# A change to a kernel

A Trainium2 kernel in raw Bass. Each change is traced through the code before it is run; then its result is given, and at the end why.

## The inputs

From the reference program:

~~~python
kernel_name = 'mk_vit_tower_cls_d1_tok_img1024_r4_cc322e'
~~~

The reference program's inputs, by name, type and shape:

~~~text
x: float32 [8, 256, 256, 1]
cls_tok: float32 [1, 1, 256]
L0_tok_Wa: float32 [1024, 1]
L0_tok_ba: float32 [1]
L0_tok_Wd1: float32 [3072, 3]
L0_tok_bd1: float32 [3]
L0_tok_Wd2: float32 [12288, 3]
L0_tok_bd2: float32 [3]
L0_tok_Wd3: float32 [49152, 3]
L0_tok_bd3: float32 [3]
L0_attn_proj: float32 [16, 16, 64]
L0_attn_w_qkv: float32 [768, 256]
L0_attn_w_out: float32 [256, 256]
L0_attn_b_out: float32 [256]
L0_attn_gamma: float32 [256]
L0_attn_beta: float32 [256]
L0_attn_w1: float32 [1024, 256]
L0_attn_b1: float32 [1024]
L0_attn_w2: float32 [256, 1024]
L0_attn_b2: float32 [256]
L0_ffn_rw1: float32 [256, 1024]
L0_ffn_rb1: float32 [1024]
L0_ffn_rw2: float32 [1024, 8]
L0_ffn_rb2: float32 [8]
L0_ffn_w1: float32 [8, 256, 1024]
L0_ffn_b1: float32 [8, 1024]
L0_ffn_w2: float32 [8, 1024, 256]
L0_ffn_b2: float32 [8, 256]
~~~

## The kernel

This version passes the check below. Parts that the changes do not touch are left out, as marked.

~~~python
from contextlib import ExitStack
import concourse.bass as bass
from concourse import mybir
F32 = mybir.dt.float32
U32 = mybir.dt.uint32
I32 = mybir.dt.int32
ACT = mybir.ActivationFunctionType
ALU = mybir.AluOpType
AX_X = mybir.AxisListType.X
P = 128
B, IMG = 8, 256
D = IMG
SEQ = IMG + 1
HEADS, HD, FEAT = 16, 16, 64
PAIRS = HEADS // 2
HID = 4 * D
E = 8
KD = D // P
KH = HID // P
T = 2
EPS_LN, EPS_ATTN = 1e-5, 1e-8
TOKENS = B * SEQ
STRIPS = P // B
ROWS = IMG // STRIPS
REGION = 18 * P
MOE_TILES = (2 * TOKENS + E * (P - 1)) // P
PAY = D + 1 + E
VA = HD + 1
PW = 2 * VA
EXPERT = KD * HID + KH * D
TURNED_FIRST = 4
ROUTING_LINKS = 17
class Chain:
    def __init__(self, eng, sem):
        self.eng, self.sem, self.n, self.base = eng, sem, 0, 0
    def link(self, ins):
        self.n += 1
        ins.then_inc(self.sem, 1)
        self.eng.wait_ge(self.sem, self.base + self.n)
    def loop(self, count, links, body):
        n = self.n
        with self.eng.Fori(0, count) as it:
            self.base = it * links
            body(it)
        assert self.n - n == links, (self.n - n, links)
        self.n, self.base = n + count * links, 0
def apart(eng, passed):
    eng.sem_inc(passed, 1)
def after(eng, sem, value):
    if not isinstance(value, int) or value > 0:
        eng.wait_ge(sem, value)
def build(nc, t):
    xs_d = nc.dram_tensor("routed_rows", (E * REGION + P, PAY), F32, kind="Internal").ap()
    acc_d = nc.dram_tensor("token_sums", (TOKENS + P, D), F32, kind="Internal").ap()
    with ExitStack() as ctx:
        def sb(name, shape, dt=F32):
            return ctx.enter_context(nc.sbuf_tensor(name, shape, dt))
        def sem(name):
            return ctx.enter_context(nc.semaphore(name))
        arena = sb("arena", [P, E * EXPERT])
# ... lines 61 to 65 left out
        def cut(tensor, width):
            a = cut_at[0]
            cut_at[0] += width
            assert cut_at[0] <= tensor.shape[1], (cut_at[0], tensor.shape)
            return tensor[:, a:a + width]
        def at(tensor):
            cut_at[0] = tensor
# ... lines 73 to 76 left out
        w2T = cut(dense, KH * D).rearrange("p (k n) -> p k n", k=KH)
        rw1 = cut(dense, KD * HID).rearrange("p (k n) -> p k n", k=KD)
        projbd = cut(dense, KD * 8 * FEAT).rearrange("p (k n) -> p k n", k=KD)
        rw2 = cut(dense, KH * E).rearrange("p (k n) -> p k n", k=KH)
        at(0)
        xs = [cut(dense, PAY) for _ in range(2)]
# ... lines 83 to 85 left out
        ybias = [cut(dense, D) for _ in range(2)]
        y = [cut(dense, D) for _ in range(2)]
        at(0)
        img = cut(arena, ROWS * IMG)
        lohi = cut(arena, ROWS * IMG)
        det = {1: cut(arena, 3 * 1024)}
        app = {1: cut(arena, 1024)}
        det[2], app[2] = cut(arena, 3 * 256), cut(arena, 256)
        det[3], app[3] = cut(arena, 3 * 64), cut(arena, 64)
        wd = {2: cut(arena, 9 * 256)}
        at(16384)
        wd[1] = cut(arena, 9 * 1024)
        wd[3] = cut(arena, 9 * 64)
        wa = cut(arena, 64)
        raw_qkv = cut(arena, 6 * D).rearrange("p (m n) -> p m n", m=6)
        raw_o = cut(arena, KD * D).rearrange("p (m n) -> p m n", m=KD)
        raw_w1 = cut(arena, KH * D).rearrange("p (m n) -> p m n", m=KH)
        raw_w2 = cut(arena, KD * HID).rearrange("p (m n) -> p m n", m=KD)
        raw_cols = cut(arena, P)
        at(0)
        xn = [cut(arena, T * D).rearrange("p (t n) -> p t n", t=T) for _ in range(2)]
        xnb = [cut(arena, T * D).rearrange("p (t n) -> p t n", t=T) for _ in range(2)]
        xnT = [cut(arena, KD * IMG).rearrange("p (k n) -> p k n", k=KD) for _ in range(2)]
        qT = [cut(arena, KD * IMG).rearrange("p (k n) -> p k n", k=KD) for _ in range(2)]
        kT = [cut(arena, KD * IMG).rearrange("p (k n) -> p k n", k=KD) for _ in range(2)]
        va = [cut(arena, T * HEADS * VA).rearrange("p (t h d) -> p t h d", t=T, h=HEADS) for _ in range(2)]
        kf = [cut(arena, T * HEADS * FEAT).rearrange("p (t c n) -> p t c n", t=T, c=KD) for _ in range(2)]
        qf = [cut(arena, PAIRS * IMG).rearrange("p (m n) -> p m n", m=PAIRS) for _ in range(2)]
        lin = [cut(arena, 512) for _ in range(4)]
        kvbd = [cut(arena, PAIRS * PW).rearrange("p (m n) -> p m n", m=PAIRS) for _ in range(2)]
        att = [cut(arena, T * D).rearrange("p (t n) -> p t n", t=T) for _ in range(2)]
        attT = [cut(arena, KD * IMG).rearrange("p (k n) -> p k n", k=KD) for _ in range(2)]
        catt = cut(arena, B * D).rearrange("p (b n) -> p b n", b=B)
        c_va = cut(arena, HEADS * VA).rearrange("p (h d) -> p h d", h=HEADS)
        c_kf = cut(arena, HEADS * FEAT)
        c_kl = cut(arena, HEADS * FEAT)
        t_mv = [cut(arena, T * 2).rearrange("p (t n) -> p t n", t=T) for _ in range(2)]
        t_rstd = [cut(arena, T).rearrange("p (t n) -> p t n", t=T) for _ in range(2)]
        at(0)
        xh = [cut(dense, T * D).rearrange("p (t n) -> p t n", t=T) for _ in range(2)]
        x2 = cut(dense, T * D).rearrange("p (t n) -> p t n", t=T)
        at(KD * (3 * D + D + HID + D * KH // KD + HID))
        x1b = [cut(dense, T * D).rearrange("p (t n) -> p t n", t=T) for _ in range(2)]
        at((E - 2) * EXPERT)
        x1T = [cut(arena, KD * IMG).rearrange("p (k n) -> p k n", k=KD) for _ in range(2)]
        gT = cut(arena, KH * IMG).rearrange("p (k n) -> p k n", k=KH)
        pay = [None, cut(arena, T * PAY).rearrange("p (t n) -> p t n", t=T)]
# ... lines 133 to 141 left out
        before = cut(small, P)
# ... lines 143 to 157 left out
        neg_half = cut(small, T).rearrange("p (t n) -> p t n", t=T)
        den = cut(small, (T + 1) * HEADS).rearrange("p (t h) -> p t h", t=T + 1)
        c_xT, c_qT, c_kT = (cut(small, KD) for _ in range(3))
        c_qf, c_ql = cut(small, PAIRS), cut(small, PAIRS)
# ... lines 162 to 192 left out
        first = cut(dense, E + 1)
        owner = cut(dense, MOE_TILES)
        step = cut(dense, MOE_TILES)
        rowt = cut(dense, MOE_TILES)
        jump = cut(dense, E + 1)
        owner_i, row_i = (cut(dense, MOE_TILES).bitcast(I32) for _ in range(2))
        used_i = cut(dense, E).bitcast(I32)
        padrow = cut(dense, PAY)
        bank = [ctx.enter_context(nc.psum_tensor(f"bank{i}", [P, 512], F32)) for i in range(8)]
        psT, psL, psF, psKV, psAT = bank[0], bank[1:3], bank[3:5], bank[5], bank[6:8]
        psO, psLG, psRK = bank[6:8], bank[1], bank[2]
        psUP = [bank[3:5], bank[1:3]]
        img_loaded = [sem("img_loaded0"), sem("img_loaded1")]
        wd1_loaded = sem("wd1_loaded")
        wd2_loaded = sem("wd2_loaded")
        wd3_loaded = sem("wd3_loaded")
        wa_loaded = sem("wa_loaded")
        smalls_loaded = sem("smalls_loaded")
        first_raws_loaded = sem("first_raws_loaded")
        raw_loaded = sem("raw_loaded")
        direct_loaded = sem("direct_loaded")
        dve_passed = sem("dve_passed")
        pool_passed = sem("pool_passed")
        iota_ready = sem("iota_ready")
        consts_ready = sem("consts_ready")
        pool_step = sem("pool_step")
        dve_step = sem("dve_step")
        act_step = sem("act_step")
        dots_ready = sem("dots_ready")
        totals_ready = sem("totals_ready")
        logits_ready = sem("logits_ready")
        exps_ready = sem("exps_ready")
        image_ready = sem("image_ready")
        relaid0 = sem("relaid0")
        relaid = sem("relaid")
        wT_ps = sem("wT_ps")
        wT_sb = sem("wT_sb")
        c_norm = sem("c_norm")
        c_ps = sem("c_ps")
        c_done = sem("c_done")
        catt_moved = sem("catt_moved")
        cattT_ps = sem("cattT_ps")
        cattT_sb = sem("cattT_sb")
        c_out_ps = sem("c_out_ps")
        c_x1 = sem("c_x1")
        c_var = sem("c_var")
        c_root = sem("c_root")
        t_var = sem("t_var")
        t_root = sem("t_root")
        x_var = sem("x_var")
        x_root = sem("x_root")
        m_var = sem("m_var")
        m_root = sem("m_root")
        ln_ready = sem("ln_ready")
        xnb_ready = sem("xnb_ready")
# ... lines 248 to 310 left out
        def vector(name):
            return t[name].rearrange("(o n) -> o n", o=1)
        def each_image(ap):
            return ap.rearrange("s (o n) -> o s n", o=1).to_broadcast([B, STRIPS, ap.shape[1]])
# ... lines 315 to 333 left out
        def feature_rows(par, i):
            if i < 4:
                return kf[par][:, i // 2, i % 2, :]
            return qf[par][:, 2 * (i - 4):2 * (i - 4) + 2, :].rearrange("p m n -> p (m n)")
        def block_of(raw, m, k):
            return raw[:, m, k * P:(k + 1) * P]
# ... lines 340 to 359 left out
        def root(pool, link, n, tiles, asked, answered, count, mv=mv, rstd=rstd):
            pool.wait_ge(asked, count)
            apart(pool, pool_passed)
            link(pool.tensor_scalar(rstd[0:n, 0:tiles, :], mv[0:n, 0:tiles, 1:2], EPS_LN, None, ALU.add))
            pool.tensor_tensor(rstd[0:n, 0:tiles, :], rstd[0:n, 0:tiles, :], neg_half[0:n, 0:tiles, :], ALU.pow
                               ).then_inc(answered, 1)
        block = ctx.enter_context(nc.Block())
        @block.sync
        def _(sp):
            rows = t["x"].rearrange("b (s r) w c -> (b s) (r w c)", s=STRIPS)
            half_img = ROWS * IMG // 2
            for i in range(2):
                sp.dma_start(img[:, half_img * i:half_img * (i + 1)], rows[:, half_img * i:half_img * (i + 1)]
                             ).then_inc(img_loaded[i], 16)
            sp.dma_start(wa, each_image(t["L0_tok_Wa"].rearrange("(s n) k -> s (n k)", s=STRIPS))
                         ).then_inc(wa_loaded, 16)
            for lvl, loaded, w in ((3, wd3_loaded, t["L0_tok_Wd1"]), (2, wd2_loaded, t["L0_tok_Wd2"]),
                                   (1, wd1_loaded, t["L0_tok_Wd3"])):
                m = wd[lvl].shape[1] // 3
                for c in range(3):
                    src = w.rearrange("(c s n) k -> c s (n k)", c=3, s=STRIPS)[c]
                    sp.dma_start(wd[lvl][:, m * c:m * (c + 1)], each_image(src)).then_inc(loaded, 16)
            for i, (dst, src) in enumerate(raws):
                sp.dma_start(dst, src).then_inc(first_raws_loaded if i < 2 else raw_loaded, 16)
            sp.wait_ge(image_ready, 1)
            for b in range(B):
                for j in range(T):
                    p0 = STRIPS * b + STRIPS // T * j
                    sp.dma_start(h[:, T * b + j, :],
                                 img[p0:p0 + STRIPS // T, :].rearrange("p (r n) -> p r n", r=ROWS)
                                 ).then_inc(relaid if b else relaid0, 16)
            sp.wait_ge(att_ready, 3 * B)
            sp.dma_start(cx[0:B, 2, :], catt[0:1, :, :]).then_inc(catt_moved, 16)
            sp.wait_ge(c_x1, 1)
            sp.wait_ge(x1_ready, B)
            sp.wait_ge(catt_moved, 16)
            def load_expert(e, loaded):
                sp.dma_start(experts[:, e, 0:KD * HID].rearrange("p (k n) -> p k n", k=KD),
                             t["L0_ffn_w1"][e].rearrange("(k p) n -> p k n", p=P)).then_inc(loaded, 16)
                sp.dma_start(experts[:, e, KD * HID:EXPERT].rearrange("p (k n) -> p k n", k=KH),
                             t["L0_ffn_w2"][e].rearrange("(k p) n -> p k n", p=P)).then_inc(loaded, 16)
            for e in range(E - 2):
                load_expert(e, low_loaded)
            stored = [h1_stored0, h1_stored1]
            def store_h1(g, par):
                sp.wait_ge(h1_ready, g + 1)
                sp.dma_start(acc_d[bass.ds(g * SEQ + 1, IMG), :].rearrange("(t p) n -> p t n", p=P),
                             h[:, bass.ds(T * g, T), :]).then_inc(stored[par], 16)
            with sp.Fori(0, B // 2) as it:
                store_h1(2 * it, 0)
                store_h1(2 * it + 1, 1)
# ... lines 411 to 430 left out
            def load_rows(i, par, ahead):
                if ahead:
                    sp.wait_ge(xsT_ps, i - 1)
                    sp.wait_ge(slot_ready, i - 1)
                row = sp.value_load(row_i[0:1, bass.ds(i, 1)], min_val=0, max_val=E * REGION)
                sp.dma_start(xs[par], xs_d[bass.ds(row, P), :]).then_inc(loaded[par], 16)
# ... lines 437 to 445 left out
        def _(pool):
            chain = Chain(pool, pool_step)
            link = chain.link
            def triangle(out, op, base, fill, mult, pattern):
                return pool.affine_select(out=out, in_=out, compare_op=op, fill=fill, base=base,
                                          pattern=pattern, channel_multiplier=mult)
# ... lines 452 to 474 left out
            def residual(g, par):
                pool.wait_ge(ln_ready, g + 1)
                after(pool, x1_ready, g - 1)
                for j in range(T):
                    ins = pool.tensor_tensor(xnb[par][:, j, :], xn[par][:, j, :], bout_bc, ALU.add)
                ins.then_inc(xnb_ready, 1)
# ... lines 481 to 484 left out
            def attention_step(g, par):
                for i in range(8):
                    u = 8 * g + i
                    pool.wait_ge(f_exp, u + 1)
                    dst = feature_rows(par, i)
                    pool.tensor_tensor(dst, dst, lin[i % 4], ALU.add).then_inc(f_sum, 1)
                    if i == 4 and (not isinstance(g, int) or g + 3 < B):
                        root(pool, link, P, T, t_var, t_root, g + 4, t_mv[1 - par], t_rstd[1 - par])
                if not isinstance(g, int) or g + 1 < B:
                    residual(g + 1, 1 - par)
            attention_step(0, 0)
            def turn(it):
                attention_step(2 * it + 1, 1)
                attention_step(2 * it + 2, 0)
# ... lines 499 to 501 left out
            def affine(g, par):
                pool.wait_ge(xh_ready, g + 1)
                tiles, n, hx = (T, P, None) if not (isinstance(g, int) and g == B) else (1, B, cx)
                after(pool, xm_ready, g - 1)
                for j in range(tiles):
# ... lines 507 to 514 left out
            def scatter(g, par):
                pool.wait_ge(place_ready, g + 1)
                apart(pool, pool_passed)
                tail = isinstance(g, int) and g == B
                done = scat0 if par == 0 else scat1
                for j in range(1 if tail else T):
                    for k in range(2):
                        n = B if tail else P
                        idx = c_place[0:B, k:k + 1] if tail else place[par][:, k, j:j + 1]
                        pool.indirect_dma_start(
                            out=xs_d[:, :], out_offset=bass.IndirectOffsetOnAxis(ap=idx, axis=0),
                            in_=pay[par][0:n, j, :], in_offset=None).then_inc(done, 16)
            root(pool, link, P, T, x_var, x_root, 1)
            affine(0, 0)
            def routing_step(g, par):
                peeled = isinstance(g, int)
                if not peeled or 1 <= g <= B + 1:
                    n, tiles = (B, 1) if peeled and g - 1 == B else (P, T)
                    root(pool, link, n, tiles, m_var, m_root, 2 * g - 1)
                    root(pool, link, n, tiles, m_var, m_root, 2 * g)
                if not peeled or g + 1 <= B:
                    n, tiles = (B, 1) if peeled and g + 1 == B else (P, T)
                    root(pool, link, n, tiles, x_var, x_root, g + 2)
                    affine(g + 1, 1 - par)
                if not peeled or g >= 2:
                    scatter(g - 2, par)
            for g in range(3):
                routing_step(g, g % 2)
            def turn(it):
                routing_step(2 * it + 3, 1)
                routing_step(2 * it + 4, 0)
# ... lines 546 to 555 left out
            def add_rows(i, par, later):
                if later:
                    pool.wait_ge(rows_added, i * 16)
                pool.wait_ge(y_ready, i + 1)
                apart(pool, pool_passed)
                pool.indirect_dma_start(
                    out=acc_d[:, :], out_offset=bass.IndirectOffsetOnAxis(ap=slot_ids[par][:, 0:1], axis=0),
                    in_=y[par], in_offset=None, compute_op=ALU.add).then_inc(rows_added, 16)
# ... lines 564 to 569 left out
        def _(dve):
# ... lines 571 to 588 left out
                def band(ap):
                    return ap.rearrange("p (r c) -> p r c", c=side // 2)
# ... lines 591 to 605 left out
            for lvl, loaded, c0 in ((3, wd3_loaded, 1), (2, wd2_loaded, 4), (1, wd1_loaded, 7)):
# ... lines 607 to 609 left out
                for k in range(3):
                    ins = dve.tensor_tensor_reduce(junk[:, 0:n], det[lvl][:, :], w3[:, :, k], 1.0, 0.0, ALU.mult,
                                                   ALU.add, dots[:, c0 + k:c0 + k + 1])
                    if lvl == 1 and k == 2:
                        ins.then_inc(dots_ready, 1)
                    else:
# ... lines 616 to 636 left out
            for l, lvl in ((0, 3), (1, 2), (2, 1)):
                if lvl == 1:
                    dve.wait_ge(c_ps, 2)
                    dve.tensor_copy(c_qT, psT[:, 4:4 + KD])
                    dve.memset(c_va[0:1, :, HD:VA], 1.0)
                    dve.tensor_copy(c_va[0:1, :, 0:HD], psL[0][0:1, 0:D].rearrange("p (h d) -> p h d", h=HEADS))
                    dve.tensor_copy(c_kT, psT[:, 6:6 + KD]).then_inc(c_done, 1)
                q = app[lvl].shape[1]
# ... lines 645 to 648 left out
                def band(ap):
                    return ap.rearrange("p (r c) -> p r c", c=side)
# ... lines 651 to 664 left out
                if lvl == 1:
                    ins.then_inc(image_ready, 1)
                else:
                    link(ins)
            dve.wait_ge(c_ps, 3)
            for i in range(2):
                dve.tensor_scalar(c_kl[0:1, 512 * i:512 * i + 512], psAT[i][0:1, :], 0.0, None, ALU.max)
                dve.tensor_scalar(c_kf[0:1, 512 * i:512 * i + 512], psAT[i][0:1, :], 0.0, None, ALU.min)
            dve.tensor_scalar(c_ql, psL[1][:, 0:PAIRS], 0.0, None, ALU.max)
            dve.tensor_scalar(c_qf, psL[1][:, 0:PAIRS], 0.0, None, ALU.min).then_inc(c_done, 1)
            dve.tensor_tensor(cx[0:B, 1, :], cx[0:B, 1, :], bout_bc[0:B, :], ALU.add)
            dve.wait_ge(image_ready, 1)
            for i in range(2):
                dve.memset(va[i][:, :, :, HD:VA], 1.0)
                dve.memset(kvbd[i][:, :, :], 0.0)
            dve.wait_ge(c_done, 3)
            dve.wait_ge(act_step, 1)
            dve.tensor_tensor(c_qf, c_qf, c_ql, ALU.add)
            dve.tensor_tensor(c_kf[0:1, :], c_kf[0:1, :], c_kl[0:1, :], ALU.add).then_inc(c_done, 1)
            dve.wait_ge(c_done, 4)
            dve.wait_ge(relaid0, 16 * T)
            def token(g, j):
                return h[:, bass.ds(T * g + j, 1), :].rearrange("p o n -> p (o n)")
            def token_stats(g, par):
                after(dve, t_var, g)
                apart(dve, dve_passed)
                for j in range(T):
                    ins = dve.bn_stats(stats[:, j, :], token(g, j))
                link(ins)
                apart(dve, dve_passed)
                for j in range(T):
                    ins = dve.bn_aggr(t_mv[par][:, j, :], stats[:, j, :])
                ins.then_inc(t_var, 1)
            def norm_tokens(g, par):
                dve.wait_ge(t_root, g + 1)
                after(dve, xT_ps, g - 1)
                after(dve, xnb_ready, g - 1)
                for j in range(T):
                    ins = dve.tensor_scalar(xn[par][:, j, :], token(g, j), t_mv[par][:, j, 0:1], t_rstd[par][:, j, :],
                                            ALU.subtract, ALU.mult)
                ins.then_inc(ln_ready, 1)
            def v_rows(g, par):
                dve.wait_ge(v_ps, g + 1)
                after(dve, kv_ps, g - 1)
                dve.tensor_copy(va[par][:, :, :, 0:HD],
                                psL[1][:, :].rearrange("p (t h d) -> p t h d", t=T, h=HEADS)).then_inc(v_sb, 1)
            def x1_rows(g, par):
                dve.wait_ge(out_ps, g + 1)
                dve.wait_ge(xnb_ready, g + 1)
                dve.tensor_tensor(x1[:, bass.ds(T * g, T), :], psL[0][:, :].rearrange("p (t n) -> p t n", t=T),
                                  xnb[par][:, :, :], ALU.add).then_inc(x1_ready, 1)
            token_stats(0, 0)
            dve.wait_ge(relaid, 16 * (B - 1) * T)
            token_stats(1, 1)
            norm_tokens(0, 0)
            dve.wait_ge(ln_ready, 1)
            token_stats(2, 0)
            norm_tokens(1, 1)
            v_rows(0, 0)
            def attention_step(g, par):
                peeled = isinstance(g, int)
                def negatives(i):
                    dve.wait_ge(f_ps, 8 * g + i + 1)
                    dve.tensor_scalar(feature_rows(par, i), psF[i % 2][:, :], 0.0, None, ALU.min
                                      ).then_inc(f_neg, 1)
                negatives(0)
                negatives(1)
                if not peeled or g + 2 < B:
                    norm_tokens(g + 2, par)
                negatives(2)
                negatives(3)
                if not peeled or g + 3 < B:
                    token_stats(g + 3, 1 - par)
                for i in range(4, 8):
                    negatives(i)
                if not peeled or g >= 1:
                    x1_rows(g - 1, 1 - par)
                dve.wait_ge(kv_ps, g + 1)
                kvv = psKV[:, 0:PAIRS * PW].rearrange("p (m n) -> p m n", m=PAIRS)
                dve.tensor_copy(kvbd[par][0:64, :, 0:VA], kvv[0:64, :, 0:VA])
                dve.tensor_copy(kvbd[par][64:P, :, VA:PW], kvv[64:P, :, VA:PW]).then_inc(kvbd_ready, 1)
                if not peeled or g + 1 < B:
                    v_rows(g + 1, 1 - par)
                for j in range(T + 1):
                    dve.wait_ge(attn_ps, (T + 1) * g + j + 1)
                    n = P if j < T else 1
                    src = (psAT[j] if j < T else psKV)[0:n, 0:PAIRS * PW].rearrange("p (h d) -> p h d", h=HEADS)
                    d3 = den[0:n, j, :].rearrange("p (h o) -> p h o", o=1)
                    link(dve.tensor_scalar(d3, src[:, :, HD:VA], EPS_ATTN, None, ALU.add))
                    link(dve.reciprocal(den[0:n, j, :], den[0:n, j, :]))
                    dst = (att[par][:, j, :] if j < T else
                           catt[0:1, bass.ds(g, 1), :].rearrange("p o n -> p (o n)"))
                    dve.tensor_tensor(dst.rearrange("p (h d) -> p h d", h=HEADS), src[:, :, 0:HD],
                                      d3.to_broadcast([n, HEADS, HD]), ALU.mult).then_inc(att_ready, 1)
            attention_step(0, 0)
            def turn(it):
                attention_step(2 * it + 1, 1)
                attention_step(2 * it + 2, 0)
# ... lines 763 to 770 left out
            def norm_x1(g, par):
                tail = isinstance(g, int) and g == B
                after(dve, x1T_ps, g - 1)
                after(dve, x1b_ready, g - 1)
                src = ((lambda j: cx[0:B, 1, :]) if tail else
                       (lambda j: x1[:, bass.ds(T * g + j, 1), :].rearrange("p o n -> p (o n)")))
                n, tiles = (B, 1) if tail else (P, T)
                normalize(dve, link, src, lambda j: xh[par][0:n, j, :], n, tiles, x_var, x_root, g + 1
                          ).then_inc(xh_ready, 1)
            def choose(g, par):
                tail = isinstance(g, int) and g == B
                n, tiles = (B, 1) if tail else (P, T)
                dve.wait_ge(lg_ps, g + 1)
# ... lines 784 to 805 left out
            def gates(g, par):
                tail = isinstance(g, int) and g == B
                n, tiles = (B, 1) if tail else (P, T)
                dve.wait_ge(lg_half, g + 1)
# ... lines 810 to 823 left out
            def settle(g, par):
                tail = isinstance(g, int) and g == B
                n, tiles = (B, 1) if tail else (P, T)
                dve.wait_ge(rk_ps, g + 1)
# ... lines 828 to 842 left out
            def finish_rows(g, par):
                tail = isinstance(g, int) and g == B
                n, tiles = (B, 1) if tail else (P, T)
                def hrow(j):
                    return cx[0:B, 0, :] if tail else h[:, bass.ds(T * g + j, 1), :].rearrange("p o n -> p (o n)")
# ... lines 848 to 870 left out
            def routing_step(g, par):
                peeled = isinstance(g, int)
                if not peeled or 1 <= g <= B + 1:
                    finish_rows(g - 1, 1 - par)
                if not peeled or g >= 2:
                    choose(g - 2, par)
                if not peeled or g + 1 <= B:
                    norm_x1(g + 1, 1 - par)
                if not peeled or g >= 2:
                    settle(g - 2, par)
            for g in range(3):
                routing_step(g, g % 2)
            def turn(it):
                routing_step(2 * it + 3, 1)
                routing_step(2 * it + 4, 0)
# ... lines 886 to 901 left out
            for e in range(1, E + 1):
# ... lines 903 to 906 left out
                link(dve.scalar_tensor_tensor(out=rowt, in0=step, scalar=lower[:, 0, 0:1], in1=rowt, op0=ALU.mult,
                                              op1=ALU.add))
            link(dve.tensor_scalar(rowt, rowt, float(E * REGION), None, ALU.min))
            dve.tensor_copy(owner_i[:, :], owner)
            dve.tensor_copy(row_i[:, :], rowt).then_inc(tables_ready, 1)
# ... lines 912 to 916 left out
            def weights_in(i, par):
                e = dve.value_load(owner_i[0:1, bass.ds(i, 1)], min_val=0, max_val=E - 1)
                after(dve, h_ps, 2 * (i - 1))
                dve.tensor_copy(w1now[par].rearrange("p k n -> p (k n)").rearrange("p (o n) -> p o n", o=1),
                                experts[:, bass.ds(e, 1), 0:KD * HID]).then_inc(w1_ready, 1)
                after(dve, hT_sb, KH * (i - 1))
                dve.tensor_copy(b1now[par].rearrange("p (o k) -> p o k", o=1),
                                eb1T[:, bass.ds(e, 1), :]).then_inc(b1_ready, 1)
            def rows_in(i, par, turns):
                e = dve.value_load(owner_i[0:1, bass.ds(i, 1)], min_val=0, max_val=E - 1)
                dve.wait_ge(loaded[par], 16 * turns)
                after(dve, rows_added, 16 * (i - 1))
                dve.tensor_copy(gate_now[par], xs[par][:, bass.ds(e + (D + 1), 1)])
                dve.tensor_copy(slot_ids[par][:, :], xs[par][:, D:D + 1]).then_inc(slot_ready, 1)
            def tile_out(i, par):
                e = dve.value_load(owner_i[0:1, bass.ds(i, 1)], min_val=0, max_val=E - 1)
                dve.wait_ge(y_ps, i + 1)
                link(dve.tensor_tensor(ybias[par].rearrange("p (o n) -> p o n", o=1),
                                       psAT[par][:, 0:D].rearrange("p (o n) -> p o n", o=1),
                                       b2bc[:, bass.ds(e, 1), :], ALU.add))
                dve.tensor_scalar(y[par], ybias[par], gate_now[par], None, ALU.mult).then_inc(y_ready, 1)
            weights_in(0, 0)
            weights_in(1, 1)
            rows_in(0, 0, 1)
            def expert_step(i, par, turns):
                if not isinstance(i, int) or i + 2 < MOE_TILES:
                    weights_in(i + 2, par)
                if not isinstance(i, int) or i + 1 < MOE_TILES:
                    rows_in(i + 1, 1 - par, turns + par)
                tile_out(i, par)
            expert_step(0, 0, 1)
            expert_step(1, 1, 1)
            def turn(it):
                expert_step(2 * it + 2, 0, it + 2)
                expert_step(2 * it + 3, 1, it + 2)
            chain.loop(MOE_TILES // 2 - 2, 2, turn)
            expert_step(MOE_TILES - 2, 0, MOE_TILES // 2)
            expert_step(MOE_TILES - 1, 1, MOE_TILES // 2)
        @block.scalar
        def _(act):
            for dst, src in smalls:
                act.dma_start(dst, src).then_inc(smalls_loaded, 16)
            act.dma_start(rw1, t["L0_ffn_rw1"].rearrange("(k p) n -> p k n", p=P)).then_inc(direct_loaded, 16)
            act.dma_start(rw2, t["L0_ffn_rw2"].rearrange("(k p) n -> p k n", p=P)).then_inc(direct_loaded, 16)
            act.wait_ge(iota_ready, 1)
            for hh in range(HEADS):
                p0, c0 = HD * (hh % 8), FEAT * (hh % 8)
                act.dma_start(projbd[p0:p0 + HD, hh // 8, c0:c0 + FEAT],
                              t["L0_attn_proj"][hh]).then_inc(direct_loaded, 16)
            def turned_out(u):
                dst, blocks = turned[u]
                act.wait_ge(wT_ps, u + 1)
                src = psF[u % 2][:, :]
                if len(dst.shape) == 3:
                    src = src.rearrange("p (a n) -> p a n", a=dst.shape[1])
                act.copy(dst, src).then_inc(wT_sb, 1)
            for u in range(TURNED_FIRST):
                turned_out(u)
            act.wait_ge(logits_ready, 1)
            act.activation(gate[:, 0:1], gate[:, 0:1], ACT.Exp, scale=-1.0)
            act.activation(gate[:, 1:10], gate[:, 1:10], ACT.Exp).then_inc(exps_ready, 1)
            for u in range(TURNED_FIRST, len(turned)):
                turned_out(u)
            act.wait_ge(wT_ps, len(turned) + 1)
# ... lines 981 to 984 left out
            def tokens_T(g, par):
                act.wait_ge(xT_ps, g + 1)
                after(act, v_ps, g - 1)
                act.copy(xnT[par][:, :, :], psT[:, :].rearrange("p (k n) -> p k n", k=KD)).then_inc(xT_sb, 1)
            def q_T(g, par):
                act.wait_ge(q_ps, g + 1)
                after(act, f_ps, 8 * (g - 1))
                act.copy(qT[par][:, :, :], psL[1][:, :].rearrange("p (k n) -> p k n", k=KD)).then_inc(q_sb, 1)
            def k_T(g, par):
                act.wait_ge(k_ps, g + 1)
                act.copy(kT[par][:, :, :], psL[0][:, :].rearrange("p (k n) -> p k n", k=KD)).then_inc(k_sb, 1)
            def att_T(g, par):
                act.wait_ge(attT_ps, g + 1)
                act.copy(attT[par][:, :, :], psT[:, :].rearrange("p (k n) -> p k n", k=KD)).then_inc(attT_sb, 1)
# ... lines 999 to 1004 left out
                def bank_out(i):
                    u = 8 * g + i
                    act.wait_ge(f_neg, u + 1)
                    after(act, f_sum, u - 3)
                    act.activation(lin[i % 4], psF[i % 2][:, :], ACT.Relu).then_inc(f_read, 1)
                    act.activation(feature_rows(par, i), feature_rows(par, i), ACT.Exp).then_inc(f_exp, 1)
# ... lines 1011 to 1037 left out
            def x1_T(g, par):
                tail = isinstance(g, int) and g == B
                n = B if tail else IMG
                act.wait_ge(x1T_ps, g + 1)
                for k in range(KD):
                    ins = act.activation(x1T[par][:, k, 0:n], psT[:, k * IMG:k * IMG + n], ACT.Identity,
                                         bias=betaT[:, k:k + 1], scale=gammaT[:, k:k + 1])
                ins.then_inc(x1T_sb, 1)
            def xm_T(g, par):
                tail = isinstance(g, int) and g == B
                n = B if tail else IMG
                act.wait_ge(xmT_ps, g + 1)
                act.copy(xmT[par][:, :, 0:n], psT[:, :].rearrange("p (k n) -> p k n", k=KD)[:, :, 0:n]
                         ).then_inc(xmT_sb, 1)
            def hidden(g, first_use, func, bias, dst, n):
                for i in range(4):
                    act.wait_ge(m_ps, first_use + i + 1)
                    for m in range(2):
                        ins = act.activation(dst[:, 2 * i + m, 0:n], psF[i % 2][:, m * IMG:m * IMG + n], func,
                                             bias=bias[:, 2 * i + m:2 * i + m + 1])
                    ins.then_inc(m_sb, 1)
            x1_T(0, 0)
            def routing_step(g, par):
                peeled = isinstance(g, int)
                if not peeled or g <= B:
                    n = B if peeled and g == B else IMG
                    hidden(g, 8 * g - 4 if not peeled or g else 0, ACT.Gelu, b1T, gT, n)
                if not peeled or 1 <= g <= B + 1:
                    n = B if peeled and g - 1 == B else IMG
                    xm_T(g - 1, 1 - par)
                    hidden(g - 1, 8 * g if not peeled or g <= B else 8 * g - 4, ACT.Silu, rb1T, rT, n)
                if not peeled or g + 1 <= B:
                    x1_T(g + 1, 1 - par)
                if not peeled or g >= 2:
                    tiles, rows = (1, B) if peeled and g - 2 == B else (T, P)
                    act.wait_ge(lg_gap, g - 1)
                    act.activation(half[0:rows, 0:tiles, :], gap[0:rows, 0:tiles, :], ACT.Tanh, scale=0.5
# ... lines 1075 to 1082 left out
            def rows_T(i, par):
                act.wait_ge(xsT_ps, i + 1)
                act.copy(xsT[par], psT[:, 0:D]).then_inc(xsT_sb, 1)
            def hidden_rows(i, par):
                act.wait_ge(b1_ready, i + 1)
                for c in range(2):
                    act.wait_ge(h_ps, 2 * i + c + 1)
                    for m in range(4):
                        k = 4 * c + m
                        act.activation(hT[par][:, k, :], psUP[par][c][:, P * m:P * m + P], ACT.Silu,
                                       bias=b1now[par][:, k:k + 1]).then_inc(hT_sb, 1)
# ... lines 1094 to 1096 left out
            def expert_step(i, par):
                if not isinstance(i, int) or i + 1 < MOE_TILES:
                    hidden_rows(i + 1, 1 - par)
                if not isinstance(i, int) or i + 2 < MOE_TILES:
                    rows_T(i + 2, par)
# ... lines 1102 to 1109 left out
        def _(pe):
            def mm(out, lhsT, rhs, start=True, stop=True, **kw):
                return pe.matmul(out, lhsT, rhs, start=start, stop=stop, **kw)
            pe.wait_ge(consts_ready, 1)
            def turn_block(u):
                after(pe, wT_sb, u - 1)
                for i, src in enumerate(turned[u][1]):
                    ins = pe.transpose(psF[u % 2][:, P * i:P * i + P], src, ident)
                ins.then_inc(wT_ps, 1)
# ... lines 1119 to 1121 left out
            ins.then_inc(c_ps, 1)
            pe.wait_ge(first_raws_loaded, 16 * 2)
            for u in range(TURNED_FIRST):
                turn_block(u)
            pe.wait_ge(dots_ready, 1)
            mm(psKV[:, 0:10], same, dots).then_inc(totals_ready, 1)
            pe.wait_ge(c_done, 1)
            pe.wait_ge(wT_sb, TURNED_FIRST)
            for i in range(4):
                for k in range(KD):
                    mm(psT[:, 4 + i:5 + i], wqkvT[:, k, P * i:P * i + P], c_xT[:, k:k + 1], k == 0, k == KD - 1)
            for k in range(KD):
                ins = mm(psL[0][0:1, 0:D], c_xT[:, k:k + 1], wqkvT[:, k, 2 * D:3 * D], k == 0, k == KD - 1)
            ins.then_inc(c_ps, 1)
            pe.wait_ge(raw_loaded, 16 * (len(raws) - 2))
            for u in range(TURNED_FIRST, len(turned)):
                turn_block(u)
            pe.wait_ge(wT_sb, len(turned) - 1)
            pe.transpose(psF[len(turned) % 2][:, 0:84], raw_cols[0:84, :], ident[0:84, 0:84]).then_inc(wT_ps, 1)
            pe.wait_ge(c_done, 2)
            pe.wait_ge(direct_loaded, 16 * (2 + HEADS))
            for c in range(2):
                mm(psAT[c][0:1, :], c_kT[:, c:c + 1], projbd[:, c, :])
            for m in range(PAIRS):
                ins = mm(psL[1][:, m:m + 1], projbd[:, m // 4, P * (m % 4):P * (m % 4) + P], c_qT[:, m // 4:m // 4 + 1])
            ins.then_inc(c_ps, 1)
            def tokens_T(g, par):
                pe.wait_ge(ln_ready, g + 1)
                after(pe, xT_sb, g)
                after(pe, attT_sb, g - 2)
                for j in range(T):
                    for k in range(KD):
                        ins = pe.transpose(psT[:, k * IMG + j * P:k * IMG + j * P + P],
                                           xn[par][:, j, k * P:k * P + P], ident)
                ins.then_inc(xT_ps, 1)
            def qk(g, par, half_):
                if half_:
                    dst, done = psL[0], k_ps
                else:
                    dst, done = psL[1], q_ps
                    pe.wait_ge(xT_sb, g + 1)
# ... lines 1163 to 1169 left out
            def values(g, par):
                pe.wait_ge(q_sb, g + 1)
                for j in range(T):
                    for k in range(KD):
                        ins = mm(psL[1][:, j * D:(j + 1) * D], xnT[par][:, k, j * P:j * P + P],
                                 wqkvT[:, k, 2 * D:3 * D], k == 0, k == KD - 1)
                ins.then_inc(v_ps, 1)
            def features(g, par, i):
                u = 8 * g + i
                after(pe, f_read, u - 1)
                if i < 4:
                    ins = mm(psF[i % 2][:, :], kT[par][:, i % 2, (i // 2) * P:(i // 2) * P + P], projbd[:, i % 2, :])
                else:
                    for m in range(2):
                        pair = 2 * (i - 4) + m
                        c0 = P * (pair % 4)
                        ins = mm(psF[i % 2][:, m * IMG:(m + 1) * IMG], projbd[:, pair // 4, c0:c0 + P],
                                 qT[par][:, pair // 4, :])
                ins.then_inc(f_ps, 1)
            def att_T(g, par):
                pe.wait_ge(att_ready, (T + 1) * g + T)
                pe.wait_ge(xT_sb, g + 3 if not isinstance(g, int) or g + 3 <= B else B)
                for j in range(T):
                    for k in range(KD):
                        ins = pe.transpose(psT[:, k * IMG + j * P:k * IMG + j * P + P],
                                           att[par][:, j, k * P:k * P + P], ident)
                ins.then_inc(attT_ps, 1)
            def out_rows(g, par):
                pe.wait_ge(attT_sb, g + 1)
                pe.wait_ge(k_sb, g + 3 if not isinstance(g, int) or g + 3 <= B else B)
                for j in range(T):
                    for k in range(KD):
                        ins = mm(psL[0][:, j * D:(j + 1) * D], attT[par][:, k, j * P:j * P + P], woT[:, k, :],
                                 k == 0, k == KD - 1)
                ins.then_inc(out_ps, 1)
            def key_values(g, par):
# ... lines 1206 to 1208 left out
                for m in range(PAIRS):
                    c0 = P * (m % 4)
                    o = psKV[:, m * PW:(m + 1) * PW]
                    for j in range(T):
                        mm(o, kf[par][:, j, m // 4, c0:c0 + P],
                           va[par][:, j, 2 * m:2 * m + 2, :].rearrange("p h d -> p (h d)"),
                           m == 0 and j == 0, False, skip_group_check=True)
                    ins = mm(o, c_kf[0:1, m * P:m * P + P],
                             c_va[0:1, 2 * m:2 * m + 2, :].rearrange("p h d -> p (h d)"), False, m == PAIRS - 1,
                             skip_group_check=True)
                ins.then_inc(kv_ps, 1)
            def attend(g, par):
                pe.wait_ge(f_sum, 8 * g + 8)
                pe.wait_ge(kvbd_ready, g + 1)
                for j in range(T + 1):
                    for m in range(PAIRS):
                        if j < T:
                            o, lhsT = psAT[j][:, m * PW:(m + 1) * PW], qf[par][:, m, j * P:j * P + P]
                        else:
                            o, lhsT = psKV[0:1, m * PW:(m + 1) * PW], c_qf[:, m:m + 1]
                        ins = mm(o, lhsT, kvbd[par][:, m, :])
                    ins.then_inc(attn_ps, 1)
# ... lines 1231 to 1278 left out
            def x1_T(g, par):
                tail = isinstance(g, int) and g == B
                n, tiles = (B, 1) if tail else (P, T)
                pe.wait_ge(xh_ready, g + 1)
                after(pe, xmT_sb, g - 1)
                after(pe, x1T_sb, g)
                for j in range(tiles):
                    for k in range(KD):
                        ins = pe.transpose(psT[:, k * IMG + j * P:k * IMG + j * P + n],
                                           xh[par][0:n, j, k * P:k * P + P], ident[0:n, 0:n])
                ins.then_inc(x1T_ps, 1)
            def xm_T(g, par):
                tail = isinstance(g, int) and g == B
                n, tiles = (B, 1) if tail else (P, T)
                pe.wait_ge(xm_ready, g + 1)
                after(pe, x1T_sb, g + 2 if not isinstance(g, int) or g + 2 <= B else B + 1)
                for j in range(tiles):
                    for k in range(KD):
                        ins = pe.transpose(psT[:, k * IMG + j * P:k * IMG + j * P + n],
                                           pay[par][0:n, j, k * P:k * P + P], ident[0:n, 0:n])
                ins.then_inc(xmT_ps, 1)
            def hidden(first_use, w, src, n):
                for i in range(4):
                    after(pe, m_sb, first_use + i - 1)
                    for m in range(2):
                        c0 = P * (2 * i + m)
                        for k in range(KD):
                            ins = mm(psF[i % 2][:, m * IMG:m * IMG + n], w[:, k, c0:c0 + P], src[:, k, 0:n],
                                     k == 0, k == KD - 1)
                    ins.then_inc(m_ps, 1)
            def mlp_out(g, par, j, first_use):
                tail = isinstance(g, int) and g == B
                n = B if tail else P
                if j == 0:
                    pe.wait_ge(m_sb, first_use + 4)
                    after(pe, h1_ready, g)
                for k in range(KH):
                    ins = mm(psO[j][0:n, 0:D], gT[:, k, j * P:j * P + n], w2T[:, k, :], k == 0, k == KH - 1)
                ins.then_inc(mlp_ps, 1)
            def router_out(g, par, first_use):
                tail = isinstance(g, int) and g == B
                n, tiles = (B, 1) if tail else (P, T)
                pe.wait_ge(m_sb, first_use + 4)
                for j in range(tiles):
                    for k in range(KH):
                        ins = mm(psLG[0:n, j * E:(j + 1) * E], rT[:, k, j * P:j * P + n], rw2[:, k, :],
                                 k == 0, k == KH - 1)
                ins.then_inc(lg_ps, 1)
            def ranks(g):
                pe.wait_ge(mask_ready, g + 1)
                mm(psRK[:, 0:E], before, mask[:, 0, :])
                mm(psRK[:, E:2 * E], before, mask[:, 1, :], True, False)
                mm(psRK[:, E:2 * E], ones, mask[:, 0, :], False, True)
                mm(psRK[:, 2 * E:3 * E], ones, mask[:, 0, :], True, False)
                mm(psRK[:, 2 * E:3 * E], ones, mask[:, 1, :], False, True).then_inc(rk_ps, 1)
            pe.wait_ge(c_x1, 1)
            x1_T(0, 0)
            def routing_step(g, par):
                peeled = isinstance(g, int)
                mlp_use = 8 * g - 4 if not peeled or g else 0
                def router_use(g):
                    return 8 * g if not isinstance(g, int) or g <= B else 8 * g - 4
                if not peeled or g <= B:
                    pe.wait_ge(x1T_sb, g + 1)
                    hidden(mlp_use, w1T, x1T[par], B if peeled and g == B else IMG)
                if not peeled or g >= 2:
                    router_out(g - 2, par, router_use(g - 1))
                if not peeled or 1 <= g <= B + 1:
                    xm_T(g - 1, 1 - par)
                    pe.wait_ge(xmT_sb, g)
                    hidden(router_use(g), rw1, xmT[1 - par], B if peeled and g - 1 == B else IMG)
                if not peeled or g + 1 <= B:
                    x1_T(g + 1, 1 - par)
                if not peeled or g >= 2:
                    ranks(g - 2)
                if not peeled or g <= B:
                    for j in range(1 if peeled and g == B else T):
                        mlp_out(g, par, j, mlp_use)
            for g in range(3):
# ... lines 1358 to 1365 left out
            def weights(e, c0, n):
                return experts[:, bass.ds(e, 1), c0:c0 + n].rearrange("p o n -> p (o n)")
            def rows_T(i, par, turns):
                pe.wait_ge(loaded[par], 16 * turns)
                after(pe, xsT_sb, i)
                for k in range(KD):
                    ins = pe.transpose(psT[:, k * P:(k + 1) * P], xs[par][:, k * P:k * P + P], ident)
                ins.then_inc(xsT_ps, 1)
            def up(i, par):
                pe.wait_ge(w1_ready, i + 1)
                pe.wait_ge(xsT_sb, i + 1)
                after(pe, hT_sb, KH * (i - 1))
                for c in range(2):
                    for m in range(4):
                        c0 = P * (4 * c + m)
                        for k in range(KD):
                            ins = mm(psUP[par][c][:, P * m:P * m + P], w1now[par][:, k, c0:c0 + P],
                                     xsT[par][:, k * P:k * P + P], k == 0, k == KD - 1)
                    ins.then_inc(h_ps, 1)
            def down(i, par):
                e = pe.value_load(owner_i[0:1, bass.ds(i, 1)], min_val=0, max_val=E - 1)
                pe.wait_ge(hT_sb, KH * (i + 1))
                after(pe, y_ready, i - 1)
                for k in range(KH):
                    ins = mm(psAT[par][:, 0:D], hT[par][:, k, :], weights(e, KD * HID + k * D, D), k == 0, k == KH - 1)
                ins.then_inc(y_ps, 1)
# ... lines 1392 to 1396 left out
            def expert_step(i, par, turns):
                if not isinstance(i, int) or i + 1 < MOE_TILES:
                    up(i + 1, 1 - par)
                if not isinstance(i, int) or i + 2 < MOE_TILES:
                    rows_T(i + 2, par, turns + 1)
                down(i, par)
# ... lines 1403 to 1409 left out
_INS = ["x", "cls_tok", "L0_tok_Wa", "L0_tok_ba", "L0_tok_Wd1", "L0_tok_bd1", "L0_tok_Wd2", "L0_tok_bd2",
        "L0_tok_Wd3", "L0_tok_bd3", "L0_attn_proj", "L0_attn_w_qkv", "L0_attn_w_out", "L0_attn_b_out",
        "L0_attn_gamma", "L0_attn_beta", "L0_attn_w1", "L0_attn_b1", "L0_attn_w2", "L0_attn_b2",
        "L0_ffn_rw1", "L0_ffn_rb1", "L0_ffn_rw2", "L0_ffn_rb2", "L0_ffn_w1", "L0_ffn_b1", "L0_ffn_w2", "L0_ffn_b2"]
def kernel(**inputs):
    import numpy as _np
# ... lines 1416 to 1420 left out
    for name in _INS:
        a = _np.ascontiguousarray(inputs[name])
        arrays[f"in_{name}"] = a
        tensors[name] = nc.dram_tensor(f"in_{name}", a.shape, _mybir.dt.from_np(a.dtype), kind="ExternalInput").ap()
    tensors["out"] = nc.dram_tensor("out_tokens", (B, SEQ, D), F32, kind="ExternalOutput").ap()
# ... lines 1426 to 1429 left out
~~~

## The check

Each version is built for the chip and then run in the instruction-level simulator with its race detector on. The run must end, and the outputs must be finite and agree with the reference within bounds. A version can fail by a data race, a semaphore race, a deadlock, NaN or inf, wrong values, a read of memory that it has not written, or a refusal by the build. The simulator fills memory that was never written with NaN and refuses most reads of bytes that still belong to an earlier tile.

## Change 1, to the kernel above

~~~diff
--- before.py
+++ after.py
@@ -210,6 +210,7 @@
         smalls_loaded = sem("smalls_loaded")
         first_raws_loaded = sem("first_raws_loaded")
         raw_loaded = sem("raw_loaded")
+        router_loaded = sem("router_loaded")
         direct_loaded = sem("direct_loaded")
         dve_passed = sem("dve_passed")
         pool_passed = sem("pool_passed")
@@ -223,8 +224,7 @@
         logits_ready = sem("logits_ready")
         exps_ready = sem("exps_ready")
         image_ready = sem("image_ready")
-        relaid0 = sem("relaid0")
-        relaid = sem("relaid")
+        relaid = [sem(f"relaid{i}") for i in range(4)]
         wT_ps = sem("wT_ps")
         wT_sb = sem("wT_sb")
         c_norm = sem("c_norm")
@@ -381,13 +381,15 @@
                     sp.dma_start(wd[lvl][:, m * c:m * (c + 1)], each_image(src)).then_inc(loaded, 16)
             for i, (dst, src) in enumerate(raws):
                 sp.dma_start(dst, src).then_inc(first_raws_loaded if i < 2 else raw_loaded, 16)
+            sp.dma_start(rw1, t["L0_ffn_rw1"].rearrange("(k p) n -> p k n", p=P)).then_inc(router_loaded, 16)
+            sp.dma_start(rw2, t["L0_ffn_rw2"].rearrange("(k p) n -> p k n", p=P)).then_inc(router_loaded, 16)
             sp.wait_ge(image_ready, 1)
             for b in range(B):
                 for j in range(T):
                     p0 = STRIPS * b + STRIPS // T * j
                     sp.dma_start(h[:, T * b + j, :],
                                  img[p0:p0 + STRIPS // T, :].rearrange("p (r n) -> p r n", r=ROWS)
-                                 ).then_inc(relaid if b else relaid0, 16)
+                                 ).then_inc(relaid[min(b, 3)], 16)
             sp.wait_ge(att_ready, 3 * B)
             sp.dma_start(cx[0:B, 2, :], catt[0:1, :, :]).then_inc(catt_moved, 16)
             sp.wait_ge(c_x1, 1)
@@ -682,7 +684,7 @@
             dve.tensor_tensor(c_qf, c_qf, c_ql, ALU.add)
             dve.tensor_tensor(c_kf[0:1, :], c_kf[0:1, :], c_kl[0:1, :], ALU.add).then_inc(c_done, 1)
             dve.wait_ge(c_done, 4)
-            dve.wait_ge(relaid0, 16 * T)
+            dve.wait_ge(relaid[0], 16 * T)
             def token(g, j):
                 return h[:, bass.ds(T * g + j, 1), :].rearrange("p o n -> p (o n)")
             def token_stats(g, par):
@@ -714,10 +716,11 @@
                 dve.tensor_tensor(x1[:, bass.ds(T * g, T), :], psL[0][:, :].rearrange("p (t n) -> p t n", t=T),
                                   xnb[par][:, :, :], ALU.add).then_inc(x1_ready, 1)
             token_stats(0, 0)
-            dve.wait_ge(relaid, 16 * (B - 1) * T)
+            norm_tokens(0, 0)
+            dve.wait_ge(relaid[1], 16 * T)
             token_stats(1, 1)
-            norm_tokens(0, 0)
             dve.wait_ge(ln_ready, 1)
+            dve.wait_ge(relaid[2], 16 * T)
             token_stats(2, 0)
             norm_tokens(1, 1)
             v_rows(0, 0)
@@ -733,6 +736,8 @@
                     norm_tokens(g + 2, par)
                 negatives(2)
                 negatives(3)
+                if peeled and g == 0:
+                    dve.wait_ge(relaid[3], 16 * T * (B - 3))
                 if not peeled or g + 3 < B:
                     token_stats(g + 3, 1 - par)
                 for i in range(4, 8):
@@ -956,8 +961,6 @@
         def _(act):
             for dst, src in smalls:
                 act.dma_start(dst, src).then_inc(smalls_loaded, 16)
-            act.dma_start(rw1, t["L0_ffn_rw1"].rearrange("(k p) n -> p k n", p=P)).then_inc(direct_loaded, 16)
-            act.dma_start(rw2, t["L0_ffn_rw2"].rearrange("(k p) n -> p k n", p=P)).then_inc(direct_loaded, 16)
             act.wait_ge(iota_ready, 1)
             for hh in range(HEADS):
                 p0, c0 = HD * (hh % 8), FEAT * (hh % 8)
@@ -1139,7 +1142,8 @@
             pe.wait_ge(wT_sb, len(turned) - 1)
             pe.transpose(psF[len(turned) % 2][:, 0:84], raw_cols[0:84, :], ident[0:84, 0:84]).then_inc(wT_ps, 1)
             pe.wait_ge(c_done, 2)
-            pe.wait_ge(direct_loaded, 16 * (2 + HEADS))
+            pe.wait_ge(direct_loaded, 16 * HEADS)
+            pe.wait_ge(router_loaded, 16 * 2)
             for c in range(2):
                 mm(psAT[c][0:1, :], c_kT[:, c:c + 1], projbd[:, c, :])
             for m in range(PAIRS):
~~~

### Trace

1. The diff, hunk by hunk.
 - Hunk 1 adds semaphore `router_loaded`.
 - Hunk 2 replaces `relaid0` and `relaid` by a list of four semaphores.
 - Hunk 3 has SP load `rw1` and `rw2` (in `dense`) after `raws`, counting on `router_loaded`, and has the 16 copies from `img` to `h` increment `relaid[min(b, 3)]`.
 - Hunk 4 has the DVE wait on `relaid[0]` before the first statistics.
 - Hunk 5 moves `norm_tokens(0, 0)` ahead of `token_stats(1, 1)`, removes the wait for all copies, and adds waits on `relaid[1]` and `relaid[2]`. It touches `t_mv`, `t_rstd`, `xn[0]`, `stats` and `h`.
 - Hunk 6 waits on `relaid[3]` in `attention_step(0, 0)`, before `token_stats(3, 1)`.
 - Hunk 7 drops the two router loads from the ACT queue.
 - Hunk 8 splits the PE wait into `direct_loaded` at `16 * HEADS` and `router_loaded` at 32.

2. Router loads. Does each count match its wait? ACT now issues only the 16 `projbd` copies on `direct_loaded`, so 16 * 16 = 256, which is what `pe.wait_ge(direct_loaded, 16 * HEADS)` asks. SP issues two copies on `router_loaded`, giving 32, and `pe.wait_ge(router_loaded, 16 * 2)` needs all of both. A full count means that all data has landed. The first use of `rw1` is `hidden(router_use(g), rw1, ...)`, later on the PE queue than that wait, and so is the use of `rw2`. The destinations are plain fp32 SBUF slices and SP is an ordinary issuer for a plain copy. SP issues them before `sp.wait_ge(image_ready, 1)`, so they depend on nothing that depends on them.

3. Counts of the relaid semaphores. T = 2 and B = 8. For b = 0 the index is 0, two copies, 32. For b = 1 it is 1, 32. For b = 2 it is 2, 32. For b = 3 to 7 the index is 3, ten copies, 160. The waits are `16 * T` = 32 on the first three and `16 * T * (B - 3)` = 160 on the fourth. Each wait asks for the full total of its semaphore, so no partial set of increments can meet it. The counts hold.

4. Are the tokens in `h` present when read as statistics? `token(g, j)` reads `h[:, 2g + j, :]`.
 - `token_stats(0, 0)` reads slots 0 and 1, written by b = 0, behind `relaid[0]`.
 - `token_stats(1, 1)` reads slots 2 and 3, behind `relaid[1]`.
 - `token_stats(2, 0)` reads slots 4 and 5, behind `relaid[2]`.
 - `token_stats(3, 1)` in `attention_step(0, 0)` reads slots 6 and 7, behind `relaid[3]`, which covers b = 3 to 7 and so every later trip.
 - `norm_tokens(2, 0)`, which runs before the `relaid[3]` wait, reads slots 4 and 5, already waited for.
 Reads of `h` are covered.

5. Can the new order on the DVE deadlock? `norm_tokens(0, 0)` waits for `t_root` at 1. `root` on Pool answers after `asked` reaches its count, and `token_stats(0, 0)` puts `t_var` at 1. The Pool lines that call root for the first groups are left out; a first call asking for count 1 suffices. Nothing printed makes that first answer need `t_var` at 2. No cycle is shown.

6. Hazards on the statistics. `token_stats(1, 1)` first waits `t_var` at 1, so the earlier `bn_aggr` has finished reading `stats`. It writes `t_mv[1]`, while `norm_tokens(0, 0)` reads `t_mv[0]`. `token_stats(2, 0)` writes `t_mv[0]` again, behind the retained `dve.wait_ge(ln_ready, 1)`. That pair is ordered.

7. The removed wait. `dve.wait_ge(relaid, 16 * (B - 1) * T)` stood before `norm_tokens(0, 0)`. Did it protect more than the reads of `h`? The copies' source is `img[p0:p0 + STRIPS // T, :]`, so the question is who overwrites `img`. The layout says `at(0)` and `img = cut(arena, ROWS * IMG)`. ROWS = 256 / 16 = 16, so `img` is `arena` columns 0 to 4095 on all 128 partitions. Later comes `at(0)` again, then `xn = [cut(arena, T * D)... for _ in range(2)]`. T * D = 512, so `xn[0]` is columns 0 to 511 and `xn[1]` is 512 to 1023. `xnb` takes 1024 to 2047, `xnT` 2048 to 3071, `qT` 3072 to 4095. All of these lie on `img`.

8. The first overwrite, with numbers. `norm_tokens(0, 0)` writes `xn[par][:, j, :]` for j = 0 and 1: columns 0 to 511 over all 128 partitions. The copy for b = 1, j = 0 has p0 = 16 and reads partitions 16 to 23, columns 0 to 4095. For b = 7, j = 1, p0 = 16 * 7 + 8 = 120, partitions 120 to 127. Every copy from b = 1 to b = 7 thus reads bytes that `norm_tokens(0, 0)` writes.

9. Does anything else order those copies before the write? The DVE's waits before the write are `image_ready`, `c_done`, `act_step`, `relaid[0]` at 32 and `t_root` at 1.
 - `image_ready` only says that the source is complete, before any copy starts.
 - `relaid[0]` counts only the copies of b = 0.
 - `t_root` follows `t_var`, which follows `token_stats(0, 0)` and again only `relaid[0]`.
 - The `xT_ps` and `xnb_ready` terms ask for -1, which `after` skips.
 SP issue order does not help. The Trainium skill's page "DMA: Bandwidth & Descriptors" says that completion is not FIFO per issuing engine, and the copies of b = 0 are issued before the others anyway, so their completion says nothing about later ones. No semaphore covers copies 2 to 15 before the write.

10. Was this region otherwise untouched before? The early memsets go to `va`. After `kT` (4096 to 5119) it starts at 5120, past `img`. `kvbd`, `c_va` and `c_kf` lie further on. Up to the write of step 8, only the moved normalisation enters the source early.

11. Later writers on the same bytes. Pool's residual writes `xnb[0]` at columns 1024 to 1535 after `ln_ready` at 1, and ACT's `tokens_T` writes `xnT[0]` after the PE transposes. `norm_tokens(1, 1)` writes `xn[1]` behind only `relaid[1]` and `relaid[2]`, so b = 3 to 7 stay open there too. The new wait on `relaid[3]` comes after `negatives(3)`, too late for all of them.

12. Weighing. The router move and the four counts close. The fault is a write-after-read hazard between the DVE's `tensor_scalar` into `xn[0]` and SP's copies out of `img` for b = 1 to 7. The order is missing on every schedule, so the race detector should meet it at `norm_tokens(0, 0)`. Overwritten pixels in `h`, and so wrong values, could follow if timing allows, but they rank behind the race. The forecast is a data race in SBUF.

Verdict before the run: it fails with a data race (chance of passing: 3 in 100).

### Result

The version failed with a data race.

~~~text
RaceCondition: Single-core race (core 0)
WRITE(arena) without proper synchronization with prior op READ(arena) that updates relaid1 to 16, but this WRITE only waited on relaid1 >= 0. The prior op is SDMA packets on HWDGE queue of SP (qSPDynamicHW) engines 0,1,2,3,4,5,6,7 (#25 on engine 0).
Prior Instruction I-78 :  SP DMACopy out=[dt.float32@h_set+512:[[4096, 128], [1, 1], [1, 256]]] in=[dt.float32@arena_set+524288:[[32768, 8], [256, 16], [1, 256]]] queue=qSPDynamicHW mode=Copy oob_is_err=True cce_op=AluOpType.bypass single_packet=False ant_dge_precooked=False  update:S[relaid1]+=16
Current Instruction I-1058 : DVE TensorScalarPtr wait:S[t_root]>=1 out=[dt.float32@arena_set:[[32768, 128], [1, 256]]] in=[dt.float32@h_set:[[4096, 128], [1, 256]], dt.float32@arena_set+23408:[[32768, 128], [1, 1]], dt.float32@arena_set+23416:[[32768, 128], [1, 1]]] op0=AluOpType.subtract reverse0=False op1=AluOpType.mult reverse1=False apply_transpose=False is_tensor_scalar_addr=False is_scalar_tensor_tensor=False is_tensor_tensor_scan=False negate_second_output=False 
~~~

## Trying a fix

Steps 7 to 9 found it: I-1058 is `norm_tokens(0, 0)` writing `xn[0]`, columns 0 to 255 for j = 0. I-78 is the b = 1, j = 0 copy, whose source offset 524288 = 16 * 32768 names partition 16 of `img`; its `relaid1` count of 16 was never awaited.

~~~diff
--- before.py
+++ after.py
@@ -717,9 +717,10 @@
                                   xnb[par][:, :, :], ALU.add).then_inc(x1_ready, 1)
             token_stats(0, 0)
-            norm_tokens(0, 0)
             dve.wait_ge(relaid[1], 16 * T)
             token_stats(1, 1)
+            dve.wait_ge(relaid[2], 16 * T)
+            dve.wait_ge(relaid[3], 16 * T * (B - 3))
+            norm_tokens(0, 0)
             dve.wait_ge(ln_ready, 1)
-            dve.wait_ge(relaid[2], 16 * T)
             token_stats(2, 0)
             norm_tokens(1, 1)
@@ -737,6 +738,4 @@
                 negatives(2)
                 negatives(3)
-                if peeled and g == 0:
-                    dve.wait_ge(relaid[3], 16 * T * (B - 3))
                 if not peeled or g + 3 < B:
                     token_stats(g + 3, 1 - par)
~~~

All four totals, 32, 32, 32 and 160, now precede the first write over `img`; later writers of `xnb`, `xnT`, `qT` and `xn[1]` follow `ln_ready`. Only statistics run ahead, and `t_mv` lies past `img`. `token_stats(1, 1)` asks only for `t_var` at 1, so no cycle appears. The copies wait for nothing from the DVE after `image_ready`. The remaining risk is a hidden user of the router weights' space in the left-out lines, which seems small. Chance of passing: 93 in 100.

The patched version passed the check.

The pass confirms that full counts before `norm_tokens(0, 0)` cure the fault; it was not run on a chip. The first try's "never awaited" is false: the failing version has `dve.wait_ge(relaid[1], 16 * T)`, but after the write. The patch gives up the early first normalisation and keeps the router move and `token_stats(1, 1)` ahead of the last copies. Moving `xn` alone off `img`'s columns would not be enough with the early normalisation kept: `xnb` and `xnT` lie on `img` too, and their first writers wait on `ln_ready` or what follows it, not on the later copies.

## Why change 1 failed

The rule comes from the code's layout plus the Trainium skill's page "DMA: Bandwidth & Descriptors": only the full semaphore count shows that a copy has landed. Before the change, `dve.wait_ge(relaid, 16 * (B - 1) * T)` preceded `norm_tokens(0, 0)` and protected the source as well as the reads of `h`.

A chip could be harmed: nothing holds the DVE back while a copy still reads its source, and `h` could receive normalised values (not run).

The trace in hindsight. The real cause was reached. Steps 7 to 9 decided it. Step 9's list of the DVE's waits is incomplete, as it leaves out `dve.wait_ge(c_ps, 3)` among others; the PE raises that count without waiting for any of the copies out of `img`, so the step's conclusion stands. The message names the first pair of step 8. Step 5 leaned on left-out Pool lines for the first `root` call. The failing run reached the write behind that answer, while the patched version puts `token_stats(1, 1)` first again and so does not test the changed order to its end. The pass supports the router counts of step 2 and the relaid counts of step 3. The later writers of step 11 are the same fault; in the patched version they all follow `ln_ready`, and so the full counts.

To carry over. When a DMA completion wait is split or moved later, list the source bytes of the copies still in flight as well as their destinations, and check every buffer cut over those bytes for writes that now precede the full count.
